# A change to a kernel

A Trainium2 kernel in raw Bass. Each change is traced through the code before it is run; then its result is given, and at the end why.

## The inputs

From the reference program:

~~~python
kernel_name = 'mk_recurrent_d2_jaxref_r8_7e1c09'
~~~

The reference program's inputs, by name, type and shape:

~~~text
L0_attn_x: float32 [8, 512, 128]
L0_attn_wq: float32 [128, 128]
L0_attn_wk: float32 [128, 128]
L0_attn_wv: float32 [128, 128]
L0_attn_wo: float32 [128, 128]
L0_ffn_positions: int32 [128]
L0_ffn_theta: float32 [32]
L0_ffn_gamma1: float32 [128]
L0_ffn_gamma2: float32 [128]
L0_ffn_q_w: float32 [128, 1024]
L0_ffn_q_b: float32 [1024]
L0_ffn_k_w: float32 [128, 1024]
L0_ffn_k_b: float32 [1024]
L0_ffn_v_w: float32 [128, 1024]
L0_ffn_v_b: float32 [1024]
L0_ffn_o_w: float32 [1024, 128]
L0_ffn_o_b: float32 [128]
L0_ffn_router_w: float32 [128, 31]
L0_ffn_router_b: float32 [31]
L0_ffn_sh_w1: float32 [128, 128]
L0_ffn_sh_b1: float32 [128]
L0_ffn_sh_w2: float32 [128, 128]
L0_ffn_sh_b2: float32 [128]
L0_ffn_re_w1: float32 [31, 128, 128]
L0_ffn_re_b1: float32 [31, 128]
L0_ffn_re_w2: float32 [31, 128, 128]
L0_ffn_re_b2: float32 [31, 128]
L1_attn_q_w: float32 [128, 128]
L1_attn_k_w: float32 [128, 128]
L1_attn_v_w: float32 [128, 128]
L1_attn_b_w: float32 [4, 128]
L1_attn_q_cw: float32 [128, 4]
L1_attn_k_cw: float32 [128, 4]
L1_attn_v_cw: float32 [128, 4]
L1_attn_fir_short_w: float32 [4, 32, 5]
L1_attn_fir_long_w: float32 [4, 32, 64]
L1_attn_mlp1_w: float32 [128, 144]
L1_attn_mlp1_b: float32 [128]
L1_attn_mlp2_w: float32 [4, 128]
L1_attn_mlp2_b: float32 [4]
L1_attn_logit_temp: float32 [1]
L1_attn_conv_res_logit: float32 [4]
L1_attn_norm_w: float32 [32]
L1_attn_o_w: float32 [128, 128]
L1_ffn_gate_W: float32 [8, 128]
L1_ffn_W_gate: float32 [8, 512, 128]
L1_ffn_W_up: float32 [8, 512, 128]
L1_ffn_W_down: float32 [8, 128, 512]
~~~

## The kernel

This version passes the check below. Parts that the changes do not touch are left out, as marked.

~~~python
from contextlib import ExitStack
import concourse.bass as bass
from concourse import mybir
import numpy as np
F32 = mybir.dt.float32
BF16 = mybir.dt.bfloat16
ALU = mybir.AluOpType
ACT = mybir.ActivationFunctionType
AX = mybir.AxisListType
P = 128
B, S = 8, 512
NB = S // P
NT = B * NB
# ... lines 14 to 23 left out
HL, CH, KC, KF, KL = 4, 32, 4, 5, 64
# ... lines 25 to 31 left out
        self.eng, self.sem, self.n = eng, sem, 0
    def restart(self):
        self.eng.sem_clear(self.sem)
        self.n = 0
# ... lines 36 to 49 left out
def after(eng, sem, count):
    if not isinstance(count, int) or count > 0:
        eng.wait_ge(sem, count)
def bc(ap, n, axis=1):
    u = ap.unsqueeze(axis)
    shape = list(u.shape)
    shape[axis] = n
    return u.to_broadcast(shape)
def prepare(nc, d, st):
    with ExitStack() as ctx:
        sb = lambda name, shape, dt=F32: ctx.enter_context(nc.sbuf_tensor("p_" + name, shape, dt))
        ps = [ctx.enter_context(nc.psum_tensor(f"prep_ps{i}", [P, 512], F32)) for i in range(7)]
        sem = Signals(nc, ctx, "p_")
# ... lines 63 to 65 left out
        sq = sb("sq", [P, NB, P])
# ... lines 67 to 96 left out
        consts_in, x_in = sem("consts_in"), [sem("x_in0"), sem("x_in1")]
# ... lines 98 to 102 left out
        mid_ready, low_ready, stores = sem("mid_ready"), sem("low_ready"), sem("stores")
# ... lines 104 to 200 left out
            def products(b):
                for i in range(2):
                    v.wait_ge(qk_done, 2 * b + i + 1)
                    v.wait_ge(rot_ready, 2 * b + i)
                    nc.vector.tensor_tensor(t1[i][:, :], ps[2 + 2 * i][:, :], c0[:, :], ALU.mult)
                    nc.vector.tensor_tensor(t2[i][:, :], ps[3 + 2 * i][:, :], s0[:, :], ALU.mult).then_inc(prod_ready, 1)
# ... lines 207 to 231 left out
            def roots(b):
                a.wait_ge(var_ready, b + 1)
                nc.scalar.activation(sd[:, :], var[:, :], ACT.Sqrt).then_inc(sd_ready, 1)
                a.wait_ge(xn_ready, b + 1)
                for t in range(NB):
                    last = nc.scalar.activation(sq[:, t, :], xn[:, t, :], ACT.Square, accum_out=ssq[:, t:t + 1])
                last.then_inc(ssq_ready, 1)
                a.wait_ge(ms_ready, b + 1)
                nc.scalar.activation(rms[:, :], ms[:, :], ACT.Sqrt).then_inc(rms_ready, 1)
# ... lines 241 to 271 left out
                    last = nc.tensor.transpose(ps[0][:, t * P:(t + 1) * P], xn[:, t, :], st["ident"][:, :])
# ... lines 273 to 288 left out
                    last = nc.tensor.transpose(ps[1][:, t * P:(t + 1) * P], xf[:, t, :], st["ident"][:, :])
# ... lines 290 to 309 left out
        sb = lambda name, shape, dt=F32: ctx.enter_context(nc.sbuf_tensor("a0_" + name, shape, dt))
        ps = lambda name, shape, dt=F32: ctx.enter_context(nc.psum_tensor("a0_" + name, shape, dt))
        sem = Signals(nc, ctx, "a0_")
# ... lines 313 to 437 left out
                    last = nc.tensor.transpose(Y[:, t * P:(t + 1) * P], oT[q % 2][:, t * P:(t + 1) * P], st["ident"][:, :])
# ... lines 439 to 540 left out
    sb = lambda name, shape, dt=F32: ctx.enter_context(nc.sbuf_tensor(name, shape, dt))
    return {
        "ident": sb("ident", [P, P]), "identb": sb("identb", [P, P], BF16),
# ... lines 544 to 553 left out
        sb = lambda name, shape, dt=F32: ctx.enter_context(nc.sbuf_tensor("a1_" + name, shape, dt))
        ps = lambda name, shape: ctx.enter_context(nc.psum_tensor("a1_" + name, shape, F32))
        sem = Signals(nc, ctx, "a1_")
# ... lines 557 to 565 left out
        qT, kT = two("qT", [P, S]), two("kT", [P, S])
# ... lines 567 to 601 left out
            def project(n, c):
                b, k = n // NPAIR, n % NPAIR
                if c == 0:
                    pe.wait_ge(w_in[k], 16)
                    pe.wait_ge(xT_in[b % 2], 16 * (b // 2) + 16)
                    if n == 1:
                        pe.wait_ge(v_ready, NB)
                    elif n == 2:
                        pe.wait_ge(qk_read, 4)
                    elif n > 2:
                        pe.wait_ge(v_ready, min(NB + n - 2, 2 * B * NB))
                        pe.wait_ge(qk_read, 2 * n)
                else:
                    pe.wait_ge(qk_read, 2 * n + 1)
                nc.tensor.matmul(X[:, :], w[:, k, c * P:(c + 1) * P], xT[b % 2][:, :], start=True, stop=True)\
                    .then_inc(qk_done, 1)
# ... lines 618 to 653 left out
                            last = nc.tensor.transpose(pt_ps[:, h, at], p[g % 4][:, h, at], st["ident"][:, :])
# ... lines 655 to 677 left out
                    last = nc.tensor.transpose(Y[:, t * P:(t + 1) * P], oT[:, t * P:(t + 1) * P], st["ident"][:, :])
# ... lines 679 to 805 left out
            def keep(g):
                n = g // 3
                a.wait_ge(pT_done, g + 1)
                after(a, ctx_done, n - 1)
                for i, c in BLOCKS[g % 3]:
                    last = nc.scalar.copy(e[n % 2][:, :, 0:i + 1, i * P:(i + 1) * P],
                                          pt_ps[:, :, c:c + width(i)].rearrange("p h (j q) -> p h j q", q=P))
                last.then_inc(e_ready, 1)
# ... lines 814 to 836 left out
def route(nc, d, st, x):
    G = 2 * NB
    rounds = NT // G
    with ExitStack() as ctx:
        sb = lambda name, shape, dt=F32: ctx.enter_context(nc.sbuf_tensor("r_" + name, shape, dt))
        sem = Signals(nc, ctx, "r_")
# ... lines 843 to 845 left out
        bank = lambda banks, t: banks[t // NB][:, t % NB * P:(t % NB + 1) * P]
        sq = sb("sq", [P, G, P])
# ... lines 848 to 860 left out
        consts_in, stores, dve = sem("consts_in"), sem("stores"), sem("dve_steps")
# ... lines 862 to 961 left out
                    last = nc.tensor.transpose(bank(anT_ps, t), an[:, t, :], st["ident"][:, :])
# ... lines 963 to 973 left out
                    last = nc.tensor.transpose(bank(gT_ps, t)[0:NE, :], gates[:, t, :], st["ident"][:, :])
                last.then_inc(gT_done, 1)
def experts(nc, d, st, x):
# ... lines 977 to 979 left out
    with ExitStack() as ctx:
        sb = lambda name, shape, dt=F32: ctx.enter_context(nc.sbuf_tensor("x_" + name, shape, dt))
        sem = Signals(nc, ctx, "x_")
# ... lines 983 to 994 left out
        consts_in, stores = x["consts_in"], sem("stores")
# ... lines 996 to 1020 left out
        def _(sp):
            def load(r):
                for q in range(2):
                    for dst, name in ((anT, "anT"), (g3T, "g3T"), (gT, "gT")):
                        sp.dma_start(dst[r % 2][q][:, :], d[name][r * 2 + q, :, :]).then_inc(seq_in[r % 2][q], 16)
            load(0)
            load(1)
            for r in range(B // 2):
                for q in range(2):
                    sp.wait_ge(y_ready, r * 2 + (q + 1))
                    sp.dma_start(d["yT"][r * 2 + q, :, :], y[q][:, :]).then_inc(stores, 16)
                if r + 2 < B // 2:
                    load(r + 2)
            sp.wait_ge(stores, 16 * B)
        @block.tensor
        def _(pe):
            pe.wait_ge(consts_in, 48)
# ... lines 1038 to 1072 left out
        def _(a):
            a.wait_ge(consts_in, 48)
# ... lines 1075 to 1086 left out
        def _(v):
            v.wait_ge(consts_in, 48)
# ... lines 1089 to 1101 left out
def join0(nc, d, st):
    with ExitStack() as ctx:
        sb = lambda name, shape, dt=F32: ctx.enter_context(nc.sbuf_tensor("j_" + name, shape, dt))
        sem = Signals(nc, ctx, "j_")
# ... lines 1106 to 1117 left out
        x_ready, var_ready, sd_ready, hs_ready, hT_ready = (sem(n) for n in
                                                            ("x_ready", "var_ready", "sd_ready", "hs_ready", "hT_ready"))
        dve, kept, hs_stored = sem("dve_steps"), sem("kept"), sem("hs_stored")
# ... lines 1121 to 1129 left out
        def _(gp):
            with gp.Fori(0, B) as b:
                gp.wait_ge(cT_done, b)
                nc.gpsimd.tensor_copy(cs[:, :, :], st["ctx0"][:, bass.ds(b * NB, NB), :]).then_inc(cs_ready, 1)
        @block.tensor
        def _(pe):
            pe.wait_ge(w_in, 16)
            with pe.Fori(0, B) as b:
# ... lines 1138 to 1140 left out
                    last = nc.tensor.transpose(y_ps[:, k * P:(k + 1) * P], yT[:, k * P:(k + 1) * P], st["ident"][:, :])
# ... lines 1142 to 1145 left out
                    last = nc.tensor.transpose(cT_ps[:, k * P:(k + 1) * P], cs[:, k, :], st["ident"][:, :])
# ... lines 1147 to 1154 left out
                pe.wait_ge(hT_ready, b)
                for k in range(NB):
                    last = nc.tensor.transpose(hT_ps[:, k * P:(k + 1) * P], hs[:, k, :], st["ident"][:, :])
                last.then_inc(hT_done, 1)
        @block.vector
        def _(v):
            step = Chain(v, dve)
            with v.Fori(0, B) as b:
                step.restart()
                at = st["acc"][:, bass.ds(b * NB, NB), :]
                tiles = lambda ap: ap.rearrange("p (t d) -> p t d", d=P)
                v.wait_ge(y_done, b + 1)
                v.wait_ge(g_ready, b)
                nc.vector.tensor_tensor(f[:, :, :], tiles(y_ps[:, :]), at, ALU.add).then_inc(f_ready, 1)
                v.wait_ge(g_ready, b + 1)
                v.wait_ge(s_done, b + 1)
                step(nc.vector.tensor_tensor(t[:, :, :], tiles(s_ps[:, :]), g[:, :, :], ALU.mult))
                v.wait_ge(tile_in, b * 32 + 32)
                v.wait_ge(kept, b)
# ... lines 1174 to 1191 left out
        def _(a):
            with a.Fori(0, B) as b:
                a.wait_ge(cT_done, b + 1)
                a.wait_ge(s_done, b)
                nc.scalar.copy(cT[:, :], cT_ps[:, :]).then_inc(cT_ready, 1)
                a.wait_ge(f_ready, b + 1)
                a.wait_ge(x_ready, b)
                nc.scalar.activation(g[:, :, :], f[:, :, :], ACT.Silu).then_inc(g_ready, 1)
                a.wait_ge(x_ready, b + 1)
                nc.scalar.copy(st["acc"][:, bass.ds(b * NB, NB), :], x1[:, :, :]).then_inc(kept, 1)
                a.wait_ge(var_ready, b + 1)
                nc.scalar.activation(sd[:, :], var[:, :], ACT.Sqrt).then_inc(sd_ready, 1)
                a.wait_ge(hs_ready, b + 1)
                nc.scalar.dma_start(d["hs"][b, :, :].rearrange("(t p) d -> p t d", p=P), hs[:, :, :]).then_inc(hs_stored, 16)
                a.wait_ge(hT_done, b + 1)
                nc.scalar.copy(st["hsT"][:, bass.ds(b * S, S)], hT_ps[:, :]).then_inc(hT_ready, 1)
            a.wait_ge(hs_stored, 16 * B)
def project1(nc, d, st):
    with ExitStack() as ctx:
# ... lines 1211 to 1396 stand in the diff
    with ExitStack() as ctx:
        sb = lambda name, shape, dt=F32: ctx.enter_context(nc.sbuf_tensor("l_" + name, shape, dt))
        sem = Signals(nc, ctx, "l_")
        ps = [ctx.enter_context(nc.psum_tensor(f"l_ps{i}", [P, 512], F32)) for i in range(2)]
        flip = sb("flip", [P, P])
        back = sb("back", [P, B * (NB + 1), P])
        cuts = B * (NB + 1) * P // 512
        piece = lambda ap, i: ap[:, i * 4:(i + 1) * 4, :].rearrange("p t c -> p (t c)")
        band = [sb(f"band{i}", [P, per, P + KL]) for i in range(2)]
        m, inv, prod = (sb(name, [P, NB, CH, CH]) for name in ("m", "inv", "prod"))
# ... lines 1407 to 1409 left out
        m_in, stored, dve, inv_ready = sem("m_in"), sem("stored"), sem("dve_steps"), sem("inv_ready")
        taps = bass.AP(d["fir_long"].tensor, 0, [[per * 3 * P, n], [1, P], [3 * P, per], [1, P + KL]])
        block = ctx.enter_context(nc.Block())
        @block.sync
        def _(sp):
            sp.dma_start(flip[:, :], d["flip"]).then_inc(flip_in, 16)
            sp.dma_start(m[:, :, :, :], d["m"].rearrange("b h t c i j -> (b h t) c i j")).then_inc(m_in, 16)
            for s in range(2):
                sp.dma_start(band[s][:, :, :], taps[s, :, :, :]).then_inc(band_in[s], 16)
            with sp.Fori(1, n // 2) as i:
                for s in range(2):
                    sp.wait_ge(done, i * 2 + (s - 1))
                    sp.dma_start(band[s][:, :, :], taps[i * 2 + s, :, :, :]).then_inc(band_in[s], 16)
# ... lines 1423 to 1426 left out
        def _(pe):
            pe.wait_ge(flip_in, 16)
            for i in range(cuts):
                if i >= 2:
                    pe.wait_ge(back_ready, i - 1)
                nc.tensor.matmul(ps[i % 2][:, :], flip[:, :], piece(st["vd"], i), start=True, stop=True).then_inc(back_done, 1)
            pe.wait_ge(back_ready, cuts)
            tiles = back[:, :, :].rearrange("p (b t) c -> p b t c", t=NB + 1)
            with pe.Fori(0, n // 2) as i:
                for s in range(2):
                    pe.wait_ge(band_in[s], i * 16 + 16)
                    pe.wait_ge(ready, i * 2)
                    for k in range(per):
                        c = i * (2 * per) + (s * per + k)
                        out = ps[s][:, k * NT:(k + 1) * NT]
                        nc.tensor.matmul(out, band[s][:, k, 0:P], tiles[:, :, 1:NB + 1, c], start=True, stop=False,
                                         skip_group_check=True)
                        last = nc.tensor.matmul(out[0:KL, :], band[s][:, k, P:P + KL], tiles[:, :, 0:NB, c],
# ... lines 1445 to 1447 left out
        def _(a):
            for i in range(cuts):
                a.wait_ge(back_done, i + 1)
                nc.scalar.copy(piece(back, i), ps[i % 2][:, :]).then_inc(back_ready, 1)
            with a.Fori(0, n // 2) as i:
                for s in range(2):
                    a.wait_ge(done, i * 2 + (s + 1))
                    nc.scalar.copy(st["long"][:, :, bass.ds(i * (2 * per) + s * per, per)],
                                   ps[s][:, 0:per * NT].rearrange("p (c t) -> p t c", t=NT)).then_inc(ready, 1)
# ... lines 1457 to 1470 left out
def scan(nc, d, st):
    with ExitStack() as ctx:
        sb = lambda name, shape, dt=F32: ctx.enter_context(nc.sbuf_tensor("c_" + name, shape, dt))
        sem = Signals(nc, ctx, "c_")
        ps = [ctx.enter_context(nc.psum_tensor(f"c_ps{i}", [P, 512], F32)) for i in range(8)]
        A, WS, DS, OUT = ps[0:2], ps[2:4], ps[4:6], ps[6:8]
        inv = sb("inv", [P, B * HL, P])
        kn, kb, vb = (sb(n, [P, B, P]) for n in ("kn", "kb", "vb"))
        qT, kT = sb("qT", [P, B, P]), sb("kT", [P, B, P])
# ... lines 1480 to 1482 left out
        mask = sb("mask", [P, P])
        hmask = sb("hmask", [P, P])
        zeros = sb("zeros", [1, 512], BF16)
        consts_in, zero = sem("consts_in"), sem("zero")
# ... lines 1487 to 1493 left out
        def _(sp):
            sp.dma_start(mask[:, :], d["mask_a"]).then_inc(consts_in, 16)
            sp.dma_start(hmask[:, :], d["mask_h"]).then_inc(consts_in, 16)
            sp.wait_ge(zero, 1)
            with sp.Fori(0, NB) as t:
                sp.wait_ge(w_done, t)
                for c in range(NB):
                    cc = slice(c * CH, (c + 1) * CH)
                    sp.dma_start(inv[cc, :, cc], d["t"][:, :, t, c, :, :].rearrange("b h m j -> m (b h) j"))\
                        .then_inc(uw_in, 16)
                for i, dst in ((2, vb), (1, kb)):
                    sp.dma_start(dst[:, :, :], d["tok"][i, :, t, :, :].rearrange("b p c -> p b c")).then_inc(uw_in, 16)
# ... lines 1506 to 1509 left out
                sp.dma_start(kn[:, :, :], d["tok"][0, :, t, :, :].rearrange("b p c -> p b c")).then_inc(qk_in, 16)
        @block.gpsimd
        def _(gp):
            nc.gpsimd.memset(zeros[:, :], 0.0)
            nc.gpsimd.memset(state_[:, :, :], 0.0)
            nc.gpsimd.memset(inv[:, :, :], 0.0).then_inc(zero, 1)
        @block.tensor
        def _(pe):
            pe.wait_ge(zero, 1)
            def clear(banks):
                for bank in banks:
                    nc.tensor.matmul(bank[:, :], zeros[0:1, 0:P], zeros[0:1, :], start=True, stop=False,
                                     skip_group_check=True)
            clear(DS)
            with pe.Fori(0, NB) as t:
                pe.wait_ge(uw_in, t * (6 * 16) + 6 * 16)
                pe.wait_ge(at_ready, t * HL * 2)
                for b in range(B):
                    for h in range(HL):
                        hh = slice(h * CH, (h + 1) * CH)
# ... lines 1530 to 1534 left out
                for b in range(B):
                    for h in range(HL):
                        hh = slice(h * CH, (h + 1) * CH)
# ... lines 1538 to 1543 left out
                for k in range(HL * 2):
                    h, s = k // 2, k % 2
                    hh = slice(h * CH, (h + 1) * CH)
# ... lines 1547 to 1554 left out
                for c in range(NB):
                    cc = slice(c * CH, (c + 1) * CH)
# ... lines 1557 to 1565 left out
                    for b in range(B):
                        last = nc.tensor.matmul(DS[b // half][:, (b % half) * P:(b % half + 1) * P],
                                                kn[cc, b, :], ua[cc, b, :], start=False, stop=False,
                                                skip_group_check=True)
                    last.then_inc(ds_done, 1)
                pe.wait_ge(at_ready, t * (HL * 2) + HL * 2)
                for b in range(B):
                    for h in range(HL):
                        hh = slice(h * CH, (h + 1) * CH)
# ... lines 1575 to 1579 left out
        def _(v):
            v.wait_ge(consts_in, 32)
            v.wait_ge(zero, 1)
            seqs = lambda bank: bank[:, :].rearrange("p (b c) -> p b c", c=P)
            with v.Fori(0, NB) as t:
# ... lines 1585 to 1590 left out
                for c in range(NB):
                    cc = slice(c * CH, (c + 1) * CH)
# ... lines 1593 to 1604 left out
        def _(a):
            seqs = lambda bank: bank[:, :].rearrange("p (b c) -> p b c", c=P)
            with a.Fori(0, NB) as t:
# ... lines 1608 to 1618 left out
                for s in range(2):
                    tiles = st["delta"][:, :, :].rearrange("p (b t) c -> p b t c", t=NB)
                    last = nc.scalar.copy(tiles[:, s * half:(s + 1) * half, t, :], seqs(OUT[s]))
                last.then_inc(out_ready, 1)
def gate1(nc, d, st):
    G = NB * HL
    with ExitStack() as ctx:
        sb = lambda name, shape, dt=F32: ctx.enter_context(nc.sbuf_tensor("g_" + name, shape, dt))
        sem = Signals(nc, ctx, "g_")
        ps = [ctx.enter_context(nc.psum_tensor(f"g_ps{i}", [P, 512], F32)) for i in range(8)]
# ... lines 1629 to 1637 left out
        dev, sq, dsq = (sb(n, [P, 4, S]) for n in ("dev", "sq", "dsq"))
# ... lines 1639 to 1647 left out
        consts_in, zero, dve, act = sem("consts_in"), sem("zero"), sem("dve_steps"), sem("act_steps")
        temp0_ready, temp1_ready, temp2_ready = sem("temp0"), sem("temp1"), sem("temp2")
        x_ready, dev_ready, sq_ready, l2_ready = sem("x_ready"), sem("dev_ready"), sem("sq_ready"), sem("l2_ready")
        sum_ready, stat_ready, statT_done, statT_ready = (sem(n) for n in ("sum_ready", "stat_ready", "statT_done", "statT_ready"))
        h_done, h_ready, z_part, z_ready, ez_ready = (sem(n) for n in ("h_done", "h_ready", "z_part", "z_ready", "ez_ready"))
        o_ready, osq_ready, ms_ready, rt_ready, on_ready = (sem(n) for n in ("o_ready", "osq_ready", "ms_ready", "rt_ready", "on_ready"))
# ... lines 1654 to 1675 left out
                nc.gpsimd.tensor_copy(hT[:, :], st["hsT"][:, bass.ds(b * S, S)]).then_inc(x_ready, 1)
# ... lines 1677 to 1682 left out
        def _(v):
# ... lines 1684 to 1692 left out
            def sequence(b, x):
# ... lines 1694 to 1733 left out
                for i in range(4):
                    dst = o if i == 0 else mix
# ... lines 1736 to 1828 left out
                    last = nc.tensor.transpose(ps[5][:, t * P:(t + 1) * P], on[:, t * P:(t + 1) * P], st["ident"][:, :])
# ... lines 1830 to 1839 left out
def sinkhorn(nc, d, st):
    FOLD = 5
    with ExitStack() as ctx:
        sb = lambda name, shape, dt=F32: ctx.enter_context(nc.sbuf_tensor("k_" + name, shape, dt))
        sem = Signals(nc, ctx, "k_")
        lg_ps, t_ps, m_ps, s_ps = (ctx.enter_context(nc.psum_tensor("k_" + n, [P, 512], F32))
# ... lines 1846 to 1851 left out
        both = sb("both", [P, NT, NE2], BF16)
# ... lines 1853 to 1855 left out
        tiles, owner, passed = sb("tiles", [1, TILES1]), sb("owner", [1, TILES1]), sb("passed", [1, TILES1, NE2])
# ... lines 1857 to 1863 left out
        consts_in, lg_done, zero, dve = sem("consts_in"), sem("lg_done"), sem("zero"), sem("dve_steps")
# ... lines 1865 to 1874 left out
            sp.dma_start(tiles[:, :], d["tiles"]).then_inc(consts_in, 16)
# ... lines 1876 to 1885 left out
                last = nc.tensor.matmul(lg_ps[:, t * NE2:(t + 1) * NE2], st["hsT"][:, t * P:(t + 1) * P], w[:, :],
                                        start=True, stop=True)
# ... lines 1888 to 1891 left out
                nc.tensor.transpose(t_ps[0:NE2, 0:P], cm[:, :], st["ident"][:, :]).then_inc(cmT_done, 1)
                pe.wait_ge(topb_ready, i + 1)
                nc.tensor.matmul(m_ps[:, 0:NE2], topb[:, :], st["ident"][0:NE2, 0:NE2], start=True, stop=True)\
# ... lines 1895 to 1906 left out
        def _(v):
# ... lines 1908 to 1977 left out
            for i, s in enumerate((1, 2, 4)):
                src, dst = ends[i % 2], ends[1 - i % 2]
# ... lines 1980 to 2007 left out
def experts1(nc, d, st):
# ... lines 2009 to 2011 left out
    with ExitStack() as ctx:
        sb = lambda name, shape, dt=F32: ctx.enter_context(nc.sbuf_tensor("f_" + name, shape, dt))
        sem = Signals(nc, ctx, "f_")
        bank = lambda n: ctx.enter_context(nc.psum_tensor("f_" + n, [P, 512], F32))
# ... lines 2016 to 2023 left out
        both = [sb(f"both{i}", [P, TOPK2, NB, P]) for i in range(2)]
# ... lines 2025 to 2031 left out
        scaled, sum_ready, silu_ready, mul_ready, out_ready = (sem(n) for n in
# ... lines 2033 to 2091 left out
                    last = nc.tensor.transpose(x_ps[j % 2][:, i * P:(i + 1) * P], xr[j % 3][:, i, 0:P], st["ident"][:, :])
# ... lines 2093 to 2122 left out
        def _(a):
            def copy_x(j):
                a.wait_ge(xT_done, j + 1)
                after(a, gu_done, (j - 1) * F)
                nc.scalar.copy(xT[j % 2][:, :], x_ps[j % 2][:, 0:TILE1]).then_inc(xT_ready, 1)
            copy_x(0)
            copy_x(1)
            for j in range(TILES1):
                for f in range(F):
# ... lines 2132 to 2134 left out
                    nc.scalar.activation(g[f % 2][:, :], gu_ps[f % 2][:, 0:TILE1], ACT.Silu).then_inc(g_ready, 1)
                if j + 2 < TILES1:
                    copy_x(j + 2)
            for b in range(B):
                a.wait_ge(sum_ready, b + 1)
                after(a, mul_ready, b - 1)
                nc.scalar.activation(sg[b % 2][:, :, :], both[b % 2][:, 0, :, :], ACT.Silu).then_inc(silu_ready, 1)
        @block.vector
        def _(v):
            def keep(j):
                v.wait_ge(down_done, j + 1)
                if j >= 2:
                    v.wait_ge(y_out[j % 2], 16 * H * (j // 2))
                nc.vector.tensor_copy(yr[j % 2][:, :, :], y_ps[j % 2][:, 0:TILE1].rearrange("p (i c) -> p i c", c=P))\
                    .then_inc(yr_ready, 1)
# ... lines 2150 to 2166 left out
            def finish(b):
                at = slice(b * NB, (b + 1) * NB)
                v.wait_ge(silu_ready, b + 1)
# ... lines 2170 to 2178 left out
def program(nc, d):
    with ExitStack() as ctx:
        sb = lambda name, shape, dt=F32, c=ctx: c.enter_context(nc.sbuf_tensor(name, shape, dt))
        st = state(nc, ctx)
        st["acc"] = sb("acc", [P, NT, P])
        st["hsT"] = sb("hsT", [P, B * S])
        with ExitStack() as c1:
# ... lines 2186 to 2191 left out
            with ExitStack() as c2:
                xsem = Signals(nc, c2, "xc_")
                x = {"w": [sb(f"x_w{c}", [P, X_PER, 2 * P + 1], F32, c2) for c in range(X_GROUPS)],
                     "self": sb("x_self", [3 * NE, NE, P], F32, c2), "b2": sb("x_b2", [NE, P], F32, c2),
                     "sh_b2": sb("x_sh_b2", [P, 1], F32, c2), "consts_in": xsem("consts_in"),
# ... lines 2197 to 2202 left out
            st["vd"] = sb("vd", [P, B * (NB + 1), P], F32, c1)
            st["short"] = sb("short", [P, NT, P], F32, c1)
# ... lines 2205 to 2213 left out
        st["rows"] = sb("rows", [P, TOPK2, NT, P + 1])
        sinkhorn(nc, d, st)
        experts1(nc, d, st)
def layout(inputs):
# ... lines 2218 to 2220 left out
    wq, wk, wv, wo = (f("L0_attn_" + n) for n in ("wq", "wk", "wv", "wo"))
    a["w0"] = np.concatenate([wq.T, wq[swap].T, wk.T, wk[swap].T, wv.T, wo.T], axis=1)
# ... lines 2223 to 2226 left out
    a["cos0"] = np.cos(angles).astype(np.float32).T[lane]
    a["sin0"] = np.sin(angles).astype(np.float32).T[lane] * sign[:, None]
    a["sign"] = sign[:, None]
    a["ident"] = np.eye(P, dtype=np.float32)
    a["flip"] = np.ascontiguousarray(a["ident"][::-1])
    q, k = np.indices((P, P))
    a["mask_q"] = np.where(k > q, np.float32(NEG), np.float32(0))
    a["mask_k"] = np.ascontiguousarray(a["mask_q"].T)
# ... lines 2235 to 2243 left out
    qb, kb = f("L0_ffn_q_b"), f("L0_ffn_k_b")
    cols = [np.arange(P) + P * p for p in range(NPAIR)]
    a["w1"] = np.stack([np.concatenate([qw[:, c], kw[:, c], qb[c][:, None], qb[c][swap][:, None],
                                        kb[c][:, None], kb[c][swap][:, None]], axis=1) for c in cols])
    a["w1v"] = vw
    a["wo1"] = np.concatenate([ow.reshape(NPAIR, P, P), f("L0_ffn_v_b").reshape(NPAIR, P, 1)], axis=2)
    a["gamma2"] = f("L0_ffn_gamma2")[None]
    a["router_w"] = f("L0_ffn_router_w")
    a["router_b"] = f("L0_ffn_router_b")[None]
    a["down"] = np.arange(NE, 0, -1, dtype=np.float32)[None]
    w1s = np.concatenate([f("L0_ffn_sh_w1")[None], f("L0_ffn_re_w1")])
    w2s = np.concatenate([f("L0_ffn_sh_w2")[None], f("L0_ffn_re_w2")])
    b1s = np.concatenate([f("L0_ffn_sh_b1")[None], f("L0_ffn_re_b1")])
    a["w2"] = np.concatenate([w1s, w2s, b1s[:, :, None]], axis=2)
    a["b2"] = f("L0_ffn_re_b2")
    a["sh_b2"] = f("L0_ffn_sh_b2")[:, None]
    a["sel_e"] = np.tile(np.repeat(np.eye(NE, dtype=np.float32), P, axis=1).reshape(NE, NE, P), (3, 1, 1))
# ... lines 2261 to 2266 stand in the diff
    a["fir_long"] = taps
    same = (q // CH) == (k // CH)
    a["mask_m"] = np.where(same & (k < q), np.float32(-1), np.float32(0))
    a["mask_a"] = np.where(same & (k >= q), np.float32(1), np.float32(0))
    a["mask_h"] = same.astype(np.float32)
    mlp1 = l("mlp1_w")
    blocks = [mlp1[:, :P].T]
    for head in range(HL):
        block = np.zeros((P, P), np.float32)
        block[head * CH:head * CH + 16] = mlp1[:, P:].T
# ... lines 2277 to 2279 left out
    a["mlp2"] = l("mlp2_w").T
    a["mlp2_b"] = l("mlp2_b")[None]
    a["wo3"] = l("o_w").T
# ... lines 2283 to 2286 left out
    a["gate_w"] = m("gate_W").T
    a["down2"] = np.arange(NE2, 0, -1, dtype=np.float32)[None]
    wd = m("W_down").transpose(0, 2, 1).reshape(NE2, DF // P, P, P).transpose(0, 2, 1, 3).reshape(NE2, P, DF)
    a["wgud"] = np.stack([m("W_gate").transpose(0, 2, 1), m("W_up").transpose(0, 2, 1), wd], axis=2)
    a["below"] = np.where(q < k, np.float32(1), np.float32(0))
    a["tiles"] = np.arange(TILES1, dtype=np.float32)[None]
    token = np.arange(NT, dtype=np.int32)[None] * P + np.arange(P, dtype=np.int32)[:, None]
# ... lines 2294 to 2298 left out
def scratch(nc, d):
# ... lines 2300 to 2306 left out
    d["tok"] = dr("tok_d", (3, B, NB, P, P))
    d["chan"] = dr("chan_d", (2, B, P, S))
    d["m"] = dr("m_d", (B, HL, NB, NB, CH, CH))
# ... lines 2310 to 2312 left out
    d["t"] = dr("t_d", (B, HL, NB, NB, CH, CH))
# ... lines 2314 to 2324 left out
~~~

## The check

Each version is built for the chip and then run in the instruction-level simulator with its race detector on. The run must end, and the outputs must be finite and agree with the reference within bounds. A version can fail by a data race, a semaphore race, a deadlock, NaN or inf, wrong values, a read of memory that it has not written, or a refusal by the build. The simulator fills memory that was never written with NaN and refuses most reads of bytes that still belong to an earlier tile. The race detector takes semaphore waits and drains, with what follows from them, as order. Queue order serves between TensorE's matmuls and transposes, except in the row-tile case below; on another engine it does not order a compute instruction's write after an earlier compute instruction's read, whatever the distance. It also counts as data races, when nothing orders them, two engines on one PSUM bank and 32-partition quadrant, reads included; two matmuls from different row tiles of one tiling mode into one bank and quadrant; and two Pool instructions in which different Q7 cores both read or both write the same 16 partitions, the cores being counted from each operand's start partition. A wait on an engine's compute instruction covers its earlier compute instructions. Most reads of SBUF or PSUM bytes last written under another tensor's name are refused, padding included.

## Change 1, to the kernel above

~~~diff
--- before.py
+++ after.py
@@ -1211,186 +1211,251 @@
         sb = lambda name, shape, dt=F32: ctx.enter_context(nc.sbuf_tensor("q_" + name, shape, dt))
         sem = Signals(nc, ctx, "q_")
         ps = [ctx.enter_context(nc.psum_tensor(f"q_ps{i}", [P, 512], F32)) for i in range(8)]
+        k_ps, v_ps, q_ps = ps[0:3]
+        tok_ps = {"q": ps[3], "k": ps[4], "v": ps[5]}
+        turn_ps = [ps[6], ps[7], ps[5]]
+        m_ps = [ps[0], ps[1], ps[2], ps[6]]
+        beta_ps, short_ps = ps[7], ps[7]
         w = sb("w", [P, 3 * P + HL])
+        wq = sb("wq", [P, KC, P])
+        taps = sb("taps", [P, KC, P])
         cw = sb("cw", [P, 3, KC])
         fw = sb("fw", [P, KF])
-        lead = 16
-        pre = [sb(f"pre{i}", [P, lead + S]) for i in range(3)]
-        conv = [sb(f"conv{i}", [P, S]) for i in range(3)]
-        hT = sb("hT", [P, S])
-        qT, kT = sb("qT", [P, S]), sb("kT", [P, S])
-        vT = sb("vT", [P, lead + S])
+        conv = {name: sb("conv_" + name, [P, S]) for name in ("k", "v")}
+        chan = {name: sb("chan_" + name, [P, S]) for name in ("q", "k", "v")}
         shT = sb("shT", [P, S])
         sq = sb("sq", [P, 2, S])
-        beta = sb("beta", [P, NB, HL])
+        beta = sb("beta", [P, B, NB * HL])
         ss, rt, rn = (sb(n, [P, 2, NB * HL]) for n in ("ss", "rt", "rn"))
-        qn, kn, kb, vb = (sb(n, [P, NB, P]) for n in ("qn", "kn", "kb", "vb"))
-        nT = [sb(f"nT{i}", [P, S]) for i in range(3)]
-        m = sb("m", [P, HL, NB, P])
+        qn = sb("qn", [P, NB, P])
+        kn, kb, vb = ([sb(f"{n}{i}", [P, NB, P]) for i in range(2)] for n in ("kn", "kb", "vb"))
+        nT = [[sb(f"nT{i}{j}", [P, S]) for j in range(3)] for i in range(2)]
+        m = [sb(f"m{i}", [P, HL, NB, P]) for i in range(2)]
         mask = sb("mask", [P, P])
-        consts_in, stores, dve = sem("consts_in"), sem("stores"), sem("dve_steps")
-        hT_ready, proj_done, pre_ready, conv_ready, silu_ready = (sem(n) for n in
-            ("hT_ready", "proj_done", "pre_ready", "conv_ready", "silu_ready"))
-        short_ready, tok_done, sq_ready, ss_ready, rt_ready = (sem(n) for n in
-            ("short_ready", "tok_done", "sq_ready", "ss_ready", "rt_ready"))
-        beta_done, norm_ready, nT_done, nT_ready = (sem(n) for n in
-            ("beta_done", "norm_ready", "nT_done", "nT_ready"))
-        m_done, m_ready, sh_done, vd_ready = sem("m_done"), sem("m_ready"), sem("sh_done"), sem("vd_ready")
-        sg_ready, zero = sem("sg_ready"), sem("zero")
+        consts_in, dve, zero = sem("consts_in"), sem("dve_steps"), sem("zero")
+        beta_done, beta_ready, wq_ready = sem("beta_done"), sem("beta_ready"), sem("wq_ready")
+        proj_done = {name: sem("proj_done_" + name) for name in ("k", "v", "q")}
+        conv_ready = {name: sem("conv_ready_" + name) for name in ("k", "v")}
+        silu_ready = {name: sem("silu_ready_" + name) for name in ("k", "v", "q")}
+        short_ready, pair_done, tok_done, sq_ready, ss_ready, rt_ready = (sem(n) for n in
+            ("short_ready", "pair_done", "tok_done", "sq_ready", "ss_ready", "rt_ready"))
+        norm_ready, nT_done, nT_ready = (sem(n) for n in ("norm_ready", "nT_done", "nT_ready"))
+        m_done, m_ready, sh_done, kept = sem("m_done"), sem("m_ready"), sem("sh_done"), sem("kept")
+        tok_stored, chan_stored, m_stored = ([sem(f"{n}{i}") for i in range(2)] for n in
+                                             ("tok_stored", "chan_stored", "m_stored"))
         block = ctx.enter_context(nc.Block())
-        n_stores = 5 + NB * HL
+        seq = lambda b: slice(b * S, (b + 1) * S)
+        tile = lambda t: slice(t * P, (t + 1) * P)
+        n_m = NB * HL
         @block.sync
         def _(sp):
-            for dst, src in ((w[:, :], d["w3"]), (cw[:, :, :], d["cw"]), (fw[:, :], d["fir_short"]),
-                             (mask[:, :], d["mask_m"])):
+            for dst, src in ((w[:, :], d["w3"]), (taps[:, :, :], d["cwq"].partition_broadcast(P)), (cw[:, :, :], d["cw"]),
+                             (fw[:, :], d["fir_short"]), (mask[:, :], d["mask_m"])):
                 sp.dma_start(dst, src).then_inc(consts_in, 16)
-            with sp.Fori(0, B) as b:
+            for b in range(B):
+                z = b % 2
                 sp.wait_ge(norm_ready, b + 1)
-                for i, src in enumerate((kn, kb, vb)):
-                    sp.dma_start(d["tok"][i, b, :, :, :].rearrange("t p c -> p t c"), src[:, :, :]).then_inc(stores, 16)
+                for i, src in enumerate((kn[z], kb[z], vb[z])):
+                    sp.dma_start(d["tok"][i, b, :, :, :].rearrange("t p c -> p t c"), src[:, :, :]).then_inc(tok_stored[z], 16)
                 sp.wait_ge(nT_ready, b + 1)
                 for i in range(2):
-                    sp.dma_start(d["chan"][i, b, :, :], nT[i][:, :]).then_inc(stores, 16)
+                    sp.dma_start(d["chan"][i, b, :, :], nT[z][i][:, :]).then_inc(chan_stored[z], 16)
                 sp.wait_ge(m_ready, b + 1)
                 for h in range(HL):
                     for c in range(NB):
                         cc = slice(c * CH, (c + 1) * CH)
-                        sp.dma_start(d["m"][b, h, :, c, :, :].rearrange("t i j -> i t j"), m[cc, h, :, cc])\
-                            .then_inc(stores, 16)
-            sp.wait_ge(stores, 16 * n_stores * B)
+                        sp.dma_start(d["m"][b, h, :, c, :, :].rearrange("t i j -> i t j"), m[z][cc, h, :, cc])\
+                            .then_inc(m_stored[z], 16)
+            for z in range(2):
+                sp.wait_ge(tok_stored[z], 48 * (B // 2))
+                sp.wait_ge(chan_stored[z], 32 * (B // 2))
+                sp.wait_ge(m_stored[z], 16 * n_m * (B // 2))
         @block.gpsimd
         def _(gp):
-            for t in pre + [vT]:
-                nc.gpsimd.memset(t[:, 0:lead], 0.0)
             for b in range(B):
                 last = nc.gpsimd.memset(st["vd"][:, b * (NB + 1), :], 0.0)
             last.then_inc(zero, 1)
-            with gp.Fori(0, B) as b:
-                gp.wait_ge(beta_done, b)
-                nc.gpsimd.tensor_copy(hT[:, :], st["hsT"][:, bass.ds(b * S, S)]).then_inc(hT_ready, 1)
         @block.tensor
         def _(pe):
-            pe.wait_ge(consts_in, 64)
-            with pe.Fori(0, B) as b:
-                pe.wait_ge(hT_ready, b + 1)
-                pe.wait_ge(m_ready, b)
-                for i in range(3):
-                    nc.tensor.matmul(ps[i][:, :], w[:, i * P:(i + 1) * P], hT[:, :], start=True, stop=True)\
-                        .then_inc(proj_done, 1)
+            pe.wait_ge(consts_in, 80)
+            def project(b):
+                after(pe, m_ready, b - 1)
+                for bank, name, i in ((k_ps, "k", 1), (v_ps, "v", 2)):
+                    nc.tensor.matmul(bank[:, :], w[:, i * P:(i + 1) * P], st["hsT"][:, seq(b)], start=True, stop=True)\
+                        .then_inc(proj_done[name], 1)
+                if b == 0:
+                    pe.wait_ge(wq_ready, 1)
+                for sh in range(KC):
+                    last = nc.tensor.matmul(q_ps[:, sh:S], wq[:, KC - 1 - sh, :], st["hsT"][:, b * S:(b + 1) * S - sh],
+                                            start=sh == 0, stop=sh == KC - 1, skip_group_check=True)
+                last.then_inc(proj_done["q"], 1)
+            def turn_normed(b):
+                pe.wait_ge(norm_ready, b + 1)
+                pe.wait_ge(kept, b + 1)
+                for i, src in enumerate((qn, kn[b % 2], kb[b % 2])):
+                    for t in range(NB):
+                        last = nc.tensor.transpose(turn_ps[i][:, tile(t)], src[:, t, :], st["ident"][:, :])
+                last.then_inc(nT_done, 1)
+            def turn_raw(b):
+                for name in ("k", "q", "v"):
+                    pe.wait_ge(silu_ready[name], b + 1)
+                    if name == "v":
+                        after(pe, nT_ready, b)
+                    for t in range(NB):
+                        last = nc.tensor.transpose(tok_ps[name][:, tile(t)], chan[name][:, tile(t)], st["ident"][:, :])
+                    if name == "q":
+                        last.then_inc(pair_done, 1)
+                last.then_inc(tok_done, 1)
+            def products(b):
+                pe.wait_ge(nT_ready, b + 1)
                 for t in range(NB):
-                    last = nc.tensor.matmul(ps[3][:, t * HL:(t + 1) * HL], hT[:, t * P:(t + 1) * P],
-                                            w[:, 3 * P:3 * P + HL], start=True, stop=True)
-                last.then_inc(beta_done, 1)
-                pe.wait_ge(nT_ready, b)
-                for i, src in enumerate((qT[:, :], kT[:, :], vT[:, lead:lead + S])):
-                    pe.wait_ge(silu_ready, b * 3 + (i + 1))
-                    for t in range(NB):
-                        last = nc.tensor.transpose(ps[4 + i][:, t * P:(t + 1) * P], src[:, t * P:(t + 1) * P],
-                                                   st["ident"][:, :])
-                last.then_inc(tok_done, 1)
+                    for h in range(HL):
+                        hh = slice(h * CH, (h + 1) * CH)
+                        last = nc.tensor.matmul(m_ps[h][:, tile(t)], nT[b % 2][2][hh, tile(t)], nT[b % 2][1][hh, tile(t)],
+                                                start=True, stop=True)
+                        if t == NB - 1:
+                            last.then_inc(m_done, 1)
+            def turn_short(b):
                 pe.wait_ge(short_ready, b + 1)
-                pe.wait_ge(vd_ready, b)
                 for t in range(NB):
-                    last = nc.tensor.transpose(ps[7][:, t * P:(t + 1) * P], shT[:, t * P:(t + 1) * P], st["ident"][:, :])
+                    last = nc.tensor.transpose(short_ps[:, tile(t)], shT[:, tile(t)], st["ident"][:, :])
                 last.then_inc(sh_done, 1)
-                pe.wait_ge(norm_ready, b + 1)
-                pe.wait_ge(vd_ready, b + 1)
-                for i, src in enumerate((qn, kn, kb)):
-                    for t in range(NB):
-                        last = nc.tensor.transpose(ps[4 + i][:, t * P:(t + 1) * P], src[:, t, :], st["ident"][:, :])
-                last.then_inc(nT_done, 1)
-                pe.wait_ge(nT_ready, b + 1)
-                pe.wait_ge(sg_ready, b + 1)
-                for h in range(HL):
-                    hh = slice(h * CH, (h + 1) * CH)
-                    for t in range(NB):
-                        tt = slice(t * P, (t + 1) * P)
-                        last = nc.tensor.matmul(ps[h][:, tt], nT[2][hh, tt], nT[1][hh, tt], start=True, stop=True)
-                last.then_inc(m_done, 1)
+            for n in range(NT):
+                last = nc.tensor.matmul(beta_ps[:, n * HL:(n + 1) * HL], st["hsT"][:, tile(n)],
+                                        w[:, 3 * P:3 * P + HL], start=True, stop=True)
+            last.then_inc(beta_done, 1)
+            for b in range(B + 1):
+                if b < B:
+                    project(b)
+                if b:
+                    turn_normed(b - 1)
+                if b < B:
+                    turn_raw(b)
+                if b:
+                    products(b - 1)
+                if b < B:
+                    if b == 0:
+                        pe.wait_ge(beta_ready, 1)
+                    turn_short(b)
         @block.vector
         def _(v):
             step = Chain(v, dve)
-            v.wait_ge(consts_in, 64)
-            v.wait_ge(zero, 1)
-            with v.Fori(0, B) as b:
-                step.restart()
-                for i in range(3):
-                    v.wait_ge(pre_ready, b * 3 + (i + 1))
-                    v.wait_ge(silu_ready, b * 3)
-                    x = lambda j: pre[i][:, lead - KC + 1 + j:lead - KC + 1 + j + S]
-                    step(nc.vector.tensor_scalar(conv[i][:, :], x(0), cw[:, i, 0:1], None, ALU.mult))
-                    for j in range(1, KC):
-                        op = nc.vector.scalar_tensor_tensor(out=conv[i][:, :], in0=x(j), scalar=cw[:, i, j:j + 1],
-                                                            in1=conv[i][:, :], op0=ALU.mult, op1=ALU.add)
-                        if j < KC - 1:
-                            step(op)
-                        else:
-                            op.then_inc(conv_ready, 1)
-                v.wait_ge(silu_ready, b * 3 + 3)
-                v.wait_ge(sh_done, b)
-                x = lambda j: vT[:, lead - KF + 1 + j:lead - KF + 1 + j + S]
-                step(nc.vector.tensor_scalar(shT[:, :], x(0), fw[:, 0:1], None, ALU.mult))
-                for j in range(1, KF):
-                    op = nc.vector.scalar_tensor_tensor(out=shT[:, :], in0=x(j), scalar=fw[:, j:j + 1],
-                                                        in1=shT[:, :], op0=ALU.mult, op1=ALU.add)
-                    if j < KF - 1:
+            v.wait_ge(consts_in, 80)
+            for j in range(KC):
+                last = nc.vector.tensor_tensor(wq[:, j, :], w[:, 0:P], taps[:, j, :], ALU.mult)
+            last.then_inc(wq_ready, 1)
+            heads = lambda ap: ap.rearrange("p (g e) -> p g e", e=CH)
+            flat = lambda ap: ap.rearrange("p t (h e) -> p (t h) e", e=CH)
+            def convolve(b, name, bank, i):
+                v.wait_ge(proj_done[name], b + 1)
+                v.wait_ge(silu_ready[name], b)
+                step(nc.vector.tensor_scalar(conv[name][:, :], bank[:, :], cw[:, i, KC - 1:KC], None, ALU.mult))
+                for sh in range(1, KC):
+                    op = nc.vector.scalar_tensor_tensor(out=conv[name][:, sh:], in0=bank[:, 0:S - sh],
+                                                        scalar=cw[:, i, KC - 1 - sh:KC - sh], in1=conv[name][:, sh:],
+                                                        op0=ALU.mult, op1=ALU.add)
+                    if sh < KC - 1:
+                        step(op)
+                    else:
+                        op.then_inc(conv_ready[name], 1)
+            def shorten(b):
+                v.wait_ge(silu_ready["v"], b + 1)
+                after(v, sh_done, b)
+                step(nc.vector.tensor_scalar(shT[:, :], chan["v"][:, :], fw[:, KF - 1:KF], None, ALU.mult))
+                for sh in range(1, KF):
+                    op = nc.vector.scalar_tensor_tensor(out=shT[:, sh:], in0=chan["v"][:, 0:S - sh],
+                                                        scalar=fw[:, KF - 1 - sh:KF - sh], in1=shT[:, sh:],
+                                                        op0=ALU.mult, op1=ALU.add)
+                    if sh < KF - 1:
                         step(op)
                     else:
                         op.then_inc(short_ready, 1)
+            def squares(b):
                 v.wait_ge(sq_ready, b + 1)
                 step(nc.vector.tensor_reduce(ss[:, :, :], sq[:, :, :].rearrange("p i (g e) -> p i g e", e=CH),
                                              AX.X, ALU.add))
                 nc.vector.tensor_scalar(ss[:, :, :], ss[:, :, :], 1e-6, None, ALU.add).then_inc(ss_ready, 1)
+            def masked(b):
+                if b >= 2:
+                    v.wait_ge(m_stored[b % 2], 16 * n_m * (b // 2))
+                for h in range(HL):
+                    v.wait_ge(m_done, b * HL + h + 1)
+                    last = nc.vector.tensor_tensor(m[b % 2][:, h, :, :], m_ps[h][:, :].rearrange("p (t j) -> p t j", j=P),
+                                                   bc(mask[:, :], NB), ALU.mult)
+                last.then_inc(m_ready, 1)
+            def normalise(b):
                 v.wait_ge(rt_ready, b + 1)
                 step(nc.vector.reciprocal(rn[:, :, :], rt[:, :, :]))
-                v.wait_ge(sg_ready, b + 1)
-                step(nc.vector.tensor_scalar(beta[:, :, :], beta[:, :, :], 1e-6, None, ALU.max))
-                v.wait_ge(nT_done, b)
-                v.wait_ge(stores, b * (16 * n_stores))
-                heads = lambda ap: ap.rearrange("p (g e) -> p g e", e=CH)
-                flat = lambda ap: ap.rearrange("p t (h e) -> p (t h) e", e=CH)
-                betas = bc(beta[:, :, :].rearrange("p t h -> p (t h)"), CH, 2)
-                nc.vector.tensor_tensor(flat(qn[:, :, :]), heads(ps[4][:, :]), bc(rn[:, 0, :], CH, 2), ALU.mult)
-                nc.vector.tensor_tensor(flat(vb[:, :, :]), heads(ps[6][:, :]), betas, ALU.mult)
-                step(nc.vector.tensor_tensor(flat(kn[:, :, :]), heads(ps[5][:, :]), bc(rn[:, 1, :], CH, 2), ALU.mult))
-                nc.vector.tensor_tensor(flat(kb[:, :, :]), flat(kn[:, :, :]), betas, ALU.mult).then_inc(norm_ready, 1)
-                v.wait_ge(m_done, b + 1)
-                for h in range(HL):
-                    last = nc.vector.tensor_tensor(m[:, h, :, :], ps[h][:, :].rearrange("p (t j) -> p t j", j=P),
-                                                   bc(mask[:, :], NB), ALU.mult)
-                last.then_inc(m_ready, 1)
+                v.wait_ge(tok_done, b + 1)
+                after(v, nT_done, b)
+                if b >= 2:
+                    v.wait_ge(tok_stored[b % 2], 48 * (b // 2))
+                z = b % 2
+                betas = bc(beta[:, b, :], CH, 2)
+                nc.vector.tensor_tensor(flat(qn[:, :, :]), heads(tok_ps["q"][:, :]), bc(rn[:, 0, :], CH, 2), ALU.mult)
+                step(nc.vector.tensor_tensor(flat(kn[z][:, :, :]), heads(tok_ps["k"][:, :]), bc(rn[:, 1, :], CH, 2), ALU.mult))
+                nc.vector.tensor_tensor(flat(vb[z][:, :, :]), heads(tok_ps["v"][:, :]), betas, ALU.mult)
+                nc.vector.tensor_tensor(flat(kb[z][:, :, :]), flat(kn[z][:, :, :]), betas, ALU.mult).then_inc(norm_ready, 1)
+            for b in range(B + 1):
+                step.restart()
+                if b < B:
+                    convolve(b, "k", k_ps, 1)
+                    convolve(b, "v", v_ps, 2)
+                    shorten(b)
+                    if b == 0:
+                        v.wait_ge(beta_ready, 1)
+                        step(nc.vector.tensor_scalar(beta[:, :, :], beta[:, :, :], 1e-6, None, ALU.max))
+                    squares(b)
+                if b:
+                    masked(b - 1)
+                if b < B:
+                    normalise(b)
         @block.scalar
         def _(a):
-            with a.Fori(0, B) as b:
+            tiles = lambda ap: ap.rearrange("p (t c) -> p t c", c=P)
+            a.wait_ge(beta_done, 1)
+            nc.scalar.activation(beta[:, :, :], beta_ps[:, 0:NT * HL].rearrange("p (b g) -> p b g", b=B), ACT.Sigmoid)\
+                .then_inc(beta_ready, 1)
+            a.wait_ge(zero, 1)
+            def activate(b, name, src):
+                a.wait_ge(conv_ready[name] if name != "q" else proj_done["q"], b + 1)
+                after(a, tok_done, b)
+                if name == "v":
+                    after(a, short_ready, b)
+                nc.scalar.activation(chan[name][:, :], src[:, :], ACT.Silu).then_inc(silu_ready[name], 1)
+            def copy_turned(b):
+                z = b % 2
+                a.wait_ge(nT_done, b + 1)
+                if b >= 2:
+                    a.wait_ge(m_done, (b - 1) * HL)
+                    a.wait_ge(chan_stored[z], 32 * (b // 2))
                 for i in range(3):
-                    a.wait_ge(proj_done, b * 3 + (i + 1))
-                    a.wait_ge(conv_ready, b * 3)
-                    nc.scalar.copy(pre[i][:, lead:], ps[i][:, :]).then_inc(pre_ready, 1)
-                a.wait_ge(beta_done, b + 1)
-                nc.scalar.activation(beta[:, :, :], ps[3][:, 0:NB * HL].rearrange("p (t h) -> p t h", h=HL), ACT.Sigmoid)\
-                    .then_inc(sg_ready, 1)
-                for i, dst in enumerate((qT[:, :], kT[:, :], vT[:, lead:lead + S])):
-                    a.wait_ge(conv_ready, b * 3 + (i + 1))
-                    a.wait_ge(tok_done, b)
-                    a.wait_ge(short_ready, b)
-                    nc.scalar.activation(dst, conv[i][:, :], ACT.Silu).then_inc(silu_ready, 1)
+                    last = nc.scalar.copy(nT[z][i][:, :], turn_ps[i][:, :])
+                last.then_inc(nT_ready, 1)
+            def roots(b):
+                a.wait_ge(pair_done, b + 1)
+                after(a, ss_ready, b)
+                after(a, norm_ready, b)
+                for i, name in enumerate(("q", "k")):
+                    last = nc.scalar.activation(sq[:, i, :], tok_ps[name][:, :], ACT.Square)
+                last.then_inc(sq_ready, 1)
                 a.wait_ge(tok_done, b + 1)
-                for i in range(2):
-                    last = nc.scalar.activation(sq[:, i, :], ps[4 + i][:, :], ACT.Square)
-                last.then_inc(sq_ready, 1)
+                nc.scalar.copy(st["vd"][:, b * (NB + 1) + 1:(b + 1) * (NB + 1), :], tiles(tok_ps["v"][:, :]))
                 a.wait_ge(ss_ready, b + 1)
                 nc.scalar.activation(rt[:, :, :], ss[:, :, :], ACT.Sqrt).then_inc(rt_ready, 1)
-                a.wait_ge(norm_ready, b + 1)
-                tiles = lambda ap: ap.rearrange("p (t c) -> p t c", c=P)
-                nc.scalar.copy(st["vd"][:, bass.ds(b * 5 + 1, NB), :], tiles(ps[6][:, :]))
+            def keep(b):
                 a.wait_ge(sh_done, b + 1)
-                nc.scalar.copy(st["short"][:, bass.ds(b * NB, NB), :], tiles(ps[7][:, :])).then_inc(vd_ready, 1)
-                a.wait_ge(nT_done, b + 1)
-                a.wait_ge(m_done, b)
-                a.wait_ge(stores, b * (16 * n_stores))
-                for i in range(3):
-                    last = nc.scalar.copy(nT[i][:, :], ps[4 + i][:, :])
-                last.then_inc(nT_ready, 1)
+                nc.scalar.copy(st["short"][:, b * NB:(b + 1) * NB, :], tiles(short_ps[:, :])).then_inc(kept, 1)
+            for b in range(B + 1):
+                if b < B:
+                    activate(b, "k", conv["k"])
+                    activate(b, "q", q_ps)
+                    activate(b, "v", conv["v"])
+                if b:
+                    copy_turned(b - 1)
+                if b < B:
+                    roots(b)
+                    keep(b)
 def filter_and_solve(nc, d, st):
     per = 8
     n = P // per
@@ -2261,6 +2326,7 @@
     l = lambda name: f("L1_attn_" + name)
     a["w3"] = np.concatenate([l("q_w").T, l("k_w").T, l("v_w").T, l("b_w").T], axis=1)
     a["cw"] = np.stack([l("q_cw"), l("k_cw"), l("v_cw")], axis=1)
+    a["cwq"] = l("q_cw").T.reshape(1, KC, P)
     a["fir_short"] = l("fir_short_w").reshape(P, KF)
     taps = np.zeros((P, 3 * P), np.float32)
     taps[:, P - 1:P - 1 + KL] = l("fir_long_w").reshape(P, KL)[:, ::-1]
~~~

### Trace

1. The diff, hunk by hunk.
- Allocations in `project1`: `k_ps, v_ps, q_ps` = ps0..2; `tok_ps` q/k/v = ps3/4/5; `turn_ps` = ps6, ps7, ps5; `m_ps` = ps0, ps1, ps2, ps6; `beta_ps`, `short_ps` = ps7. New `wq`, `taps`, `chan`; `kn, kb, vb, nT, m` doubled; semaphores split by name and slot.
- Sync: five constant loads; per-slot store semaphores.
- GpSimd: only the `vd` memsets stay.
- TensorE, VectorE, ScalarE: `Fori` unrolled into `range(B + 1)`, skewed by one sequence; the q convolution moves into four matmuls.
- `layout`: new input `cwq`, shape (1, 4, 128).

2. Counts. Five loads × 16 = 80, and both readers have `wait_ge(consts_in, 80)`. Each slot serves 4 sequences: 3 × 16 = 48, 2 × 16 = 32, 16 × 16 = 256 per use, equal to the final waits. At b=2 `normalise` needs `tok_stored[0]` 48, at b=7 `tok_stored[1]` 144: all stores of the slot so far. Could a later store fill the count? Those wait on `norm_ready` b+1, raised after this wait. `chan_stored` and `m_stored` have the same form.

3. Order per trip. TensorE: project(b), turn_normed(b-1), turn_raw(b), products(b-1), turn_short(b). VectorE: convolve k, v, shorten, squares(b), masked(b-1), normalise(b). ScalarE: activate k, q, v, copy_turned(b-1), roots(b), keep(b).
Is there a cycle? Trip 0: betas, project(0) (needs `wq_ready`, raised first by VectorE), convolve, activate, turn_raw(0), roots(0) with squares(0), turn_short(0), normalise(0), keep(0). Trip 1: project(1) needs `m_ready` 0; turn_normed(0) has `norm_ready` 1 and `kept` 1; copy_turned(0) follows activate(1); turn_raw(1) gets `nT_ready` 1; products(0); masked(0) after squares(1), which needs only `pair_done` 2. roots(1) needs `ss_ready` 2, raised before masked(0). Trip 8: turn_normed(7), copy_turned(7), products(7), masked(7). Every wait has its increment earlier in some stream.

4. Banks ps0..ps2. Does project(b) overwrite what is still read? `after(pe, m_ready, b - 1)`: at b=2 it needs masked(0), the last reader of `m_ps`. Earlier readers: convolve(b-1) precedes masked(b-2) on VectorE; the Silu of `q_ps` is covered by `pe.wait_ge(silu_ready[name], b + 1)` in turn_raw(b-1). For b=1 the wait is skipped, but `silu_ready["k"]` 1 and `["v"]` 1 follow `conv_ready`, so convolve(0) is done. products(b-1) writes ps0..2 after turn_raw(b) has passed all three `silu_ready` waits at b+1. At b=8, turn_normed(7) needs `norm_ready` 8, later than masked(6) on VectorE, and that wait covers it.

5. Banks ps3, ps4. turn_raw(b) writes them after turn_normed(b-1) has `norm_ready` b; normalise(b-1) follows `rt_ready` b, which follows the Squares. ScalarE and VectorE together on one bank? normalise reads after `v.wait_ge(rt_ready, b + 1)`; the next Squares wait `after(a, norm_ready, b)`. The Squares start at `pair_done` while TensorE writes ps5, another bank.

6. Bank ps5, shared by `tok_ps["v"]` and `turn_ps[2]`. Sequence: turn_raw writes; the `vd` copy reads after `tok_done`, and is issued before the Sqrt that raises `rt_ready`; normalise reads; turn_normed writes after `norm_ready`; copy_turned reads after `nT_done`; the next write waits `after(pe, nT_ready, b)`. Each handover has its wait.

7. Bank ps6. turn_normed(b-1) writes after `norm_ready` b, which covers masked(b-2), the reader of `m_ps[3]`. products writes after `nT_ready`. masked reads head 3 at `m_done` b·4+4.
Bank ps7. The beta matmuls fill 32 × 4 = 128 columns; Sigmoid reads; turn_short(0) waits `beta_ready` 1; keep reads after `sh_done`; turn_normed waits `kept`; turn_short(b) comes after products(b-1), which waited `nT_ready` b.

8. products with the loops swapped. Heads are row tiles at partitions 0, 32, 64, 96. Do two of them share a bank? They write ps0, ps1, ps2, ps6. `m_done` rises on the four matmuls at t=3, so value b·4+h+1 marks the end of head h; the Trainium skill, "TensorE: Matmul & The Clock Gate", states that matmuls complete in program order. masked reads ps0 while TensorE finishes other banks only. Between products(b-1) and the next writes to those banks stand `m_ready` b (project(b+1)) and `norm_ready` b+1. Each row tile keeps its bank from trip to trip.

9. The q matmuls. sh=0 has `start=True` over all 512 columns and 128 partitions, setting every written-bit; sh=1..3 add into columns sh..511 from tokens 0..511-sh with tap 3-sh. The old code gave tap j the shift 3-j, the same pairing. `wq[p, j, c] = w[p, c] · taps[p, j, c]`; `q_cw` is (128, 4) by the `stack` into `cw`, so `.T.reshape(1, KC, P)` gives [j, c]. The output starts at fp32 element offsets, within one bank. How `d` gains `"cwq"` and how `partition_broadcast` treats the leading 1 lie in lines left out; element counts are 4 × 128 per partition on both sides. convolve and shorten use tap KC-1-sh and KF-1-sh likewise, and their first op writes the whole row, so the removed `lead` memsets are not missed.

10. SBUF handovers.
- `conv`: rewritten after `silu_ready[name]` b. One PSUM input per op; `cw` is an SBUF pointer scalar.
- `chan`: rewritten after `tok_done` b, and for v `short_ready` b.
- `shT`: `after(v, sh_done, b)`.
- `sq`: `after(a, ss_ready, b)`. `rt`: its reader, the reciprocal of b-1, is covered by `norm_ready` b.
- `ss`: written after normalise(b-1) waited `rt_ready` b.
- `rn`: is the write ordered after its reads in normalise(b-1)? `rt_ready` b+1 follows `after(a, norm_ready, b)`, so yes.
- `qn`: `after(v, nT_done, b)`. `kn[z]`, `kb[z]`: that wait plus `tok_stored`.
- `nT[z]`: at b=2, `m_done` 4 is the end of products(0), plus `chan_stored[0]` 32.
- `m[z]`: `m_stored` 256·(b//2).
- `beta`: Sigmoid, then the stepped max, then reads. Column (4b+t)·4+h gives `beta[:, b, t·4+h]`, the (t h) order of `flat`.
- `vd`: memsets write tile 5b, copies tiles 5b+1..5b+4, after `a.wait_ge(zero, 1)`.
- `st["hsT"]` is written in `join0` under that name and read directly.

11. `step.restart()` clears `dve` at each trip top. Is an increment in flight? The last stepped op of a trip is the `kn` product; two unstepped ops follow. `Chain.__call__` is left out. `n` is reset on restart, which fits a wait on the count after each step. The printed order is step, unstepped op, clear, as in the removed loop; the difference is that no loop edge lies between. At b=8 the clear is followed by no step. Between `wq` and the first convolve no chain is needed.

12. Space per partition in bytes: w 1552, wq and taps 4096, conv 4096, chan 6144, shT 2048, sq 4096, beta 512, ss/rt/rn 384, qn 2048, kn/kb/vb 12288, nT 12288, m 16384, mask 512, about 65 KiB. The removed set came to about 47 KiB. Printed residents: `acc`, `hsT`, `short` 16 KiB each, `vd` 20 KiB. The rest is left out, so no total can be formed; `filter_and_solve` prints 20 + 12 + 48 = 80 KiB beside the same `vd`. Semaphores number about 30.

13. Weighing. No unordered pair, short count or cycle was found. The riskiest new access is turn_raw's write of ps5 after copy_turned's read, closed by `after(pe, nT_ready, b)`; next is ps7, closed by `pe.wait_ge(kept, b + 1)`. Residual risk rests on unseen lines, for the `Chain` clear and for the `cwq` broadcast load. The forecast is a pass.

Verdict before the run: it passes the check (chance of passing: 72 in 100).

### Result

The version passed the check. It also gave the right result on a Trainium2 chip.

## Why change 1 passed

A near version failed with a data race:

~~~text
PsumBankConflict: PSUM bank conflict (core 0): DVE READ(q_ps5) and the earlier Activation READ(q_ps5) both use PSUM bank 5, partitions 0-31, and nothing orders them: the earlier instruction is Activation instruction #1606 and engine DVE is only synchronized with Activation instructions through #1605.
Prior Instruction I-22418 : ACT TensorCopy wait:S[q_tok_done]>=1 out=[dt.float32@vd_set+128:[[5120, 128], [1, 512]]] in=[dt.float32@q_ps5_set:[[512, 128], [1, 512]]] 
[cut]
~~~

From that version to this one:

~~~diff
--- before.py
+++ after.py
@@ -1440,9 +1440,9 @@
                     last = nc.scalar.activation(sq[:, i, :], tok_ps[name][:, :], ACT.Square)
                 last.then_inc(sq_ready, 1)
+                a.wait_ge(tok_done, b + 1)
+                nc.scalar.copy(st["vd"][:, b * (NB + 1) + 1:(b + 1) * (NB + 1), :], tiles(tok_ps["v"][:, :]))
                 a.wait_ge(ss_ready, b + 1)
                 nc.scalar.activation(rt[:, :, :], ss[:, :, :], ACT.Sqrt).then_inc(rt_ready, 1)
             def keep(b):
-                a.wait_ge(tok_done, b + 1)
-                nc.scalar.copy(st["vd"][:, b * (NB + 1) + 1:(b + 1) * (NB + 1), :], tiles(tok_ps["v"][:, :]))
                 a.wait_ge(sh_done, b + 1)
                 nc.scalar.copy(st["short"][:, b * NB:(b + 1) * NB, :], tiles(short_ps[:, :])).then_inc(kept, 1)
~~~

The tightest place is bank ps5, which serves as `tok_ps["v"]` and `turn_ps[2]`, and which two engines read in one trip. ScalarE copies it into `st["vd"]`, and VectorE reads it for `vb[z]` in `normalise`. The deciding rule comes from the check and from the Trainium skill, "PSUM — Partial Sum Buffer": two engines on one bank and quadrant collide, reads against reads included.

The passing version issues the `vd` copy inside `roots`, before `nc.scalar.activation(rt[:, :, :], ss[:, :, :], ACT.Sqrt).then_inc(rt_ready, 1)`. `normalise` opens with `v.wait_ge(rt_ready, b + 1)`, and by the check a wait on a compute instruction covers that engine's earlier compute instructions, so the copy is ordered first.

The near version had the copy in `keep`, after the Sqrt. Its message shows the result: the `TensorCopy` I-22418 with `wait:S[q_tok_done]>=1` (trip 0) reads `q_ps5` as Activation #1606, while DVE is synchronized only through #1605, likely the Sqrt. The DVE read is likely the `vb[z]` product, since it is the only printed VectorE read of ps5. The waits on `tok_done`, one on each engine, order both readers after TensorE, not after each other. The removed code protected its copy the other way round, with `a.wait_ge(norm_ready, b + 1)`. A chip run of the near version: not run.

The trace in hindsight. Step 6 decided it: it noted that the `vd` copy "is issued before the Sqrt that raises `rt_ready`", the ordering whose absence failed the near version. Step 12 has one false figure: the old set of tiles comes to about 51 KiB per partition (51,988 bytes), not 47; no other step rests on it. Step 13 named other ps5 and ps7 handovers as the riskiest, not the ScalarE and VectorE read pair that broke. Step 9 rested on left-out lines for `d["cwq"]` and `partition_broadcast`, step 11 on the unseen `Chain.__call__`, and step 12 formed no space total. The pass settles these: the build fit, the tap load gave right values on simulator and chip, and the race detector accepted the `dve` clear.

To carry over. A shared wait on the TensorE writer does not order two readers.
